# Macaron block: two routed expert layers around banded multi-head attention

A Trainium2 kernel in raw Bass, and a series of changes to it. Each change is traced through the code, then its result is given.

The kernel normalises and routes 2048 tokens, scatters their rows by expert into DRAM buffers, and runs gated expert tiles over them in `RUN1`. The results are gathered back and added to `x`. Four groups of 512 tokens then go through projection and banded attention, and a second expert pass, `RUN2`, follows. SP, the pool, the scalar, vector and tensor engines each run their own program, the last three over the same rounds `m`, using rotating slots such as `xin`, `ys_s` and `gb` and shared PSUM banks such as `ptb`, `acc` and `misc`. Only counting semaphores order the engines: each wait names the count that must have been reached.

## The inputs

The reference program's inputs, by name, type and shape:

~~~text
L0_attn_X: float32 [1, 2048, 128]
L0_attn_Wq: float32 [128, 1024]
L0_attn_bq: float32 [1024]
L0_attn_Wk: float32 [128, 1024]
L0_attn_Wv: float32 [128, 1024]
L0_attn_Wproj: float32 [1024, 128]
L0_attn_bproj: float32 [128]
L0_attn_Wr: float32 [128, 160]
L0_attn_br: float32 [160]
L0_attn_b_nd: float32 [10, 128]
L0_ffn_W_router: float32 [128, 8]
L0_ffn_W_gate: float32 [8, 128, 256]
L0_ffn_b_gate: float32 [8, 256]
L0_ffn_W_up: float32 [8, 128, 256]
L0_ffn_b_up: float32 [8, 256]
L0_ffn_W_out: float32 [8, 256, 128]
L0_ffn_b_out: float32 [8, 128]
~~~

## The kernel

This version passes the check below. Parts that the changes do not touch are left out, as marked.

~~~python
from contextlib import ExitStack
import concourse.bass as bass
from concourse import mybir
ALU = mybir.AluOpType
ACT = mybir.ActivationFunctionType
F32 = mybir.dt.float32
F32R = mybir.dt.float32r
U32 = mybir.dt.uint32
I32 = mybir.dt.int32
X = mybir.AxisListType.X
PE_ONLY = [mybir.EngineType.PE]
P = 128
T, D = 2048, 128
GT = 512
NGROUP = T // GT
NBLK = GT // P
NB_ALL = T // P
E, M = 8, 256
H, DQ, NB = 16, 64, 10
NR = 4 * NB
STACK = ((0, 0, NR), (NR, 0, 64 - NR), (64, 0, NR), (64 + NR, 64 - NR, NR))
NPAIR = H // 2
NQ = 4 * NBLK
NP = 2 * NQ
NH = 4 * NQ
NQK = 16
NV = 8
V_SIDE = (0, 1, 1, 0, 0, 1, 1, 0)
LAG = 2
NEG = -1.0e9
EPS = 1.0e-5
SEGS = ((0, 4, 0), (4, 12, 1), (0, 8, 1), (8, 4, 0), (12, 4, 2))
NSEG = len(SEGS)
BUF_TILES = (15, 31, 15)
NT = [2 * nb + 7 for _, nb, _ in SEGS]
T0 = [sum(NT[:r]) for r in range(NSEG)]
NTILE = sum(NT)
MAXT, MAXB = max(NT), max(nb for _, nb, _ in SEGS)
PAIRS = [(r, i, min(2, NT[r] - i)) for r in range(NSEG) for i in range(0, NT[r], 2)]
P0 = [PAIRS.index((r, 0, 2)) for r in range(NSEG)] + [len(PAIRS)]
RUN1, RUN2 = (0, P0[2]), (P0[2], P0[5])
WS = 1536
FOLD_BANK = (4, 0, 1, 2, 6, 3, 4, 0)
RT = 15
RT_SEL = 9
PX = 24
PX_IDX, PX_TE = 13, 18
X_STEP, BX_STEP, BR_STEP, PX_STEP = 4, 8, 10, 16
Z_STEPS = (7, 11, 15)
# ... lines 50 to 64 left out
USES = [("p", 0), ("p", 1), ("bias",), ("t", 0)]
# ... lines 66 to 75 left out
ROUNDS = [(0, 0, 4), (0, 4, 12)] + [(1, 4 * k, 4) for k in range(4)]
ROUND_OF_SEG = (0, 1, 3, 4, 5)
USE = {u: i for i, u in enumerate(USES)}
NORMS = ["x0", "x1", "x2", "x3", "t0", "t1", "t2", "x4", "t3", "x5", "x6", "x7"]
NORM = {u: i for i, u in enumerate(NORMS)}
def stacked_heads(c0, c1):
    found = [(h, max(c0 - NB * h, 0), min(c1 - NB * h, NB)) for h in range(4)]
    return [(h, n0, n1) for h, n0, n1 in found if n0 < n1]
def v_count(j):
    return V_SIDE[:j + 1].count(V_SIDE[j])
def side_of(i):
    return i % 4 // 2
def tiles_before(m):
    return T0[PAIRS[m][0]] + PAIRS[m][1] if m < len(PAIRS) else NTILE
def stored_before(m, slot):
    return len([k for k in range(m) if k % 2 == slot])
def z_count(g, b):
    return 4 * g + b + 1
def macaron(nc, x_in, wq, bq, wk, wv, wproj, bproj, wr, br, brev, wrt, wg, bg, wu, bu, wo, bo, out):
    with ExitStack() as ctx:
        def sb(name, shape, dt=F32):
            return ctx.enter_context(nc.sbuf_tensor(name, shape, dt))
        def sem(name):
            return ctx.enter_context(nc.semaphore(name))
        skew = nc.dram_tensor("skew", (4, 4 * P * 2 * P), F32, kind="Internal").ap()
        brow = nc.dram_tensor("brow", (2, E, 512), F32, kind="Internal").ap()
        xs = [nc.dram_tensor(f"xs{i}", (n * P, D), F32, kind="Internal").ap() for i, n in enumerate(BUF_TILES)]
        ys = [nc.dram_tensor(f"ys{i}", (n * P, D), F32, kind="Internal").ap() for i, n in enumerate(BUF_TILES)]
        bank = [ctx.enter_context(nc.psum_tensor(f"bank{i}", [P, 512], F32)) for i in range(8)]
# ... lines 105 to 116 left out
        BQ, BR, NBIAS = 0, 8, 12
# ... lines 118 to 212 left out
        def lo_count(name):
            return order.index(name) + 1 - (14 if name.startswith("qkv") else 0)
# ... lines 215 to 259 left out
        def _(sp):
            def fill(i):
# ... lines 262 to 264 left out
                sp.dma_start(xs[i].rearrange("(p n) d -> p (n d)", p=P).rearrange("p (k w) -> p k w", k=k),
                             zero[:, 0:w].unsqueeze(1).to_broadcast([P, k, w])).then_inc(filled[i], 16)
            def load_x(q):
                sp.dma_start(x[:, 4 * q:4 * q + 4, :],
                             x_in[GT * q:GT * q + GT, :].rearrange("(t p) d -> p t d", p=P)).then_inc(s_x[q], 16)
            def load_rows(m):
                r, i, k = PAIRS[m]
                if m in P0:
                    sp.wait_ge(scat[r], 32 * SEGS[r][1])
                if m == RUN2[0]:
                    sp.wait_ge(skew_stored[0], 16 * 8 * NGROUP)
# ... lines 276 to 278 left out
                src = xs[SEGS[r][2]][P * i:P * (i + k), :]
                sp.dma_start(xin[:, m % 4, 0:k, :], src.rearrange("(k p) d -> p k d", p=P)).then_inc(xin_full[m % 4], 16)
            def store_rows(m):
                r, i, k = PAIRS[m]
# ... lines 283 to 285 left out
                dst = ys[SEGS[r][2]][P * i:P * (i + k), :]
                sp.dma_start(dst.rearrange("(k p) d -> p k d", p=P), ys_s[:, m % 2, 0:k, :]).then_inc(ystored[m % 2], 16)
            def load_r(k):
                if k == 0:
# ... lines 290 to 322 left out
            def store_e(g, q):
# ... lines 324 to 327 left out
                dst = bass.AP(d.tensor, d.offset + 1, [[2 * P + 1, P], [2 * P * P, 4], [1, P]])
                sp.dma_start(dst, es[:, q % 2, :].rearrange("p (h j) -> p h j", h=4)).then_inc(skew_stored[q % 2], 16)
            def load_band(g, q):
                sp.wait_ge(skew_stored[q % 2], 16 * (8 * g + q // 2 + 1))
                if q >= 4 or g:
                    sp.wait_ge(l_ready, g * NH + 4 * (q - 4) + 4)
                else:
                    sp.wait_ge(scat[1], 32 * SEGS[1][1])
                sp.dma_start(wide[:, q % 4, :].rearrange("p (h c) -> p h c", h=4),
                             skew[q % 4].rearrange("(h p c) -> p h c", h=4, p=P)).then_inc(wide_full[q % 4], 16)
# ... lines 338 to 394 left out
        def _(pool):
            def affine(tile, pattern, base, channel, fill, op):
                return nc.gpsimd.affine_select(out=tile, in_=tile, compare_op=op, fill=fill, base=base,
                                               pattern=pattern, channel_multiplier=channel)
            def rstd_of(name):
                n = NORM[name]
                _, mv, var, rstd, nmean, nmr = norm_bufs(n)
                pool.wait_ge(mv_ready, n + 1)
                nc.gpsimd.tensor_tensor(var, mv[:, :, 1], epst[:, :], ALU.add).then_inc(var_ready, 1)
                nc.gpsimd.tensor_tensor(nmean, mv[:, :, 0], mone[:, :], ALU.mult).then_inc(var_ready, 1)
                pool.wait_ge(var_ready, 3 * n + 2)
                nc.gpsimd.tensor_tensor(rstd, var, mhalf[:, :], ALU.pow).then_inc(var_ready, 1)
                pool.wait_ge(var_ready, 3 * n + 3)
                nc.gpsimd.tensor_tensor(nmr, nmean, rstd, ALU.mult).then_inc(nmr_ready, 1)
            def scatter(r, b):
                b0, nb, buf = SEGS[r]
                src = xn_pro[:, b, :] if r < 2 else xn[:, b % 8, :]
                for k in range(2):
                    nc.gpsimd.indirect_dma_start(out=xs[buf], out_offset=bass.IndirectOffsetOnAxis(ap=idx[:, k, b:b + 1], axis=0),
                                                 in_=src, in_offset=None).then_inc(scat[r], 16)
            def scatter_all(r):
                b0, nb, buf = SEGS[r]
                pool.wait_ge(px_link[r], PX_IDX)
                if r in (0, 1, 4):
                    pool.wait_ge(filled[buf], 16)
                if r == 2:
                    for i in range(4):
                        pool.wait_ge(xin_full[i], 16 * (RUN1[1] // 4))
                if r == 3:
                    for i in range(4):
                        pool.wait_ge(xin_full[i], 16 * (RUN1[1] // 4))
                for b in range(b0, b0 + nb):
                    scatter(r, b)
            def rows_stored(r):
                for i, s in enumerate(ystored):
                    pool.wait_ge(s, 16 * stored_before(P0[r + 1], i))
            def gather(r, b):
                buf = SEGS[r][2]
                if r < 2 and b >= NBLK:
                    pool.wait_ge(comb, b - NBLK + 1)
                    if b >= 2 * NBLK:
                        pool.wait_ge(av_full, (b // NBLK - 1) * NP)
                for k in range(2):
                    dst, full = (gb[:, b % NBLK, k, :], ga_full[b % NBLK]) if r < 2 else (gb2[:, b, k, :], ga2_full[b])
                    nc.gpsimd.indirect_dma_start(out=dst, out_offset=None, in_=ys[buf],
                                                 in_offset=bass.IndirectOffsetOnAxis(ap=idx[:, k, b:b + 1], axis=0)).then_inc(full, 16)
            def attention(g):
                for p in range(NP):
                    if p == 2 and g + 1 < NGROUP:
                        rstd_of(f"t{g + 1}")
                    if p == 8 and g >= 1:
                        rstd_of(f"x{3 + g}")
                    if p == 14 and g + 1 < NGROUP:
                        pool.wait_ge(s_full, g * NQ + 4)
                        nc.gpsimd.tensor_copy(kt[:, :, 0:P], kt[:, :, GT:GT + P]).then_inc(k_carried, 1)
                    if p == 20 and g + 1 < NGROUP:
                        pool.wait_ge(av_full, g * NP + 8)
                        nc.gpsimd.tensor_copy(vt[:, 0, :], vt[:, NBLK, :]).then_inc(v_carried, 1)
                    if p >= 4:
                        pool.wait_ge(pt_full, g * NP + p - 3)
                    pool.wait_ge(rc_ready, g * NP + p + 1)
                    ri = rsum[:, 2 * p:2 * p + 2].unsqueeze(2).to_broadcast([P, 2, 256])
                    nc.gpsimd.tensor_tensor(pn_s[p % 4].rearrange("p (h c) -> p h c", h=2),
                                            ex_s[p % 4].rearrange("p (h c) -> p h c", h=2),
                                            ri, ALU.mult).then_inc(pn_ready, 1)
# ... lines 460 to 471 left out
            nc.gpsimd.iota(part_i, [[1, 1]], base=0, channel_multiplier=1).then_inc(iota_ready, 1)
            pool.wait_ge(const_ready, 10)
            affine(ident[:, :], [[-1, P]], 0, 1, 1.0, ALU.not_equal).then_inc(const_ready, 1)
            affine(fold, [[-1, P]], 0, 1, 1.0, ALU.not_equal).then_inc(const_ready, 1)
            affine(tri[:, :, :], [[1, E], [-1, E]], -1, 0, 0.0, ALU.is_ge).then_inc(const_ready, 1)
            affine(ltri_raw, [[1, P]], -1, -1, 0.0, ALU.is_ge).then_inc(const_ready, 1)
            affine(mask, [[1, P]], -(P - 1), 1, NEG, ALU.is_ge).then_inc(const_ready, 1)
            pool.wait_ge(const_ready, 15)
            affine(fold, [[0, P]], -(P - 1), 1, -1.0, ALU.not_equal).then_inc(const_ready, 1)
            pool.wait_ge(const_ready, 16)
            affine(fold, [[1, P]], -(P - 1), 0, 0.0, ALU.not_equal).then_inc(const_ready, 1)
            for q in range(4):
                rstd_of(f"x{q}")
            nc.gpsimd.memset(raw_bias[:, :], 0.0).then_inc(zeroed, 1)
            nc.gpsimd.memset(raw_r, 0.0).then_inc(zeroed, 1)
            nc.gpsimd.memset(raw_b, 0.0).then_inc(zeroed, 1)
            def split(name):
                pool.wait_ge(split_hi, hi_count(name))
                raw, hi, lo = piece[name]
                nc.gpsimd.tensor_tensor(lo, raw, hi.bitcast(F32), ALU.subtract).then_inc(split_lo_pool, 1)
            scatter_all(0)
            scatter_all(1)
            nc.gpsimd.memset(negs, NEG).then_inc(negs_ready, 1)
            for i in range(6):
                split(f"qkv{i}")
            pool.wait_ge(split_lo, lo_count("b"))
            pool.wait_ge(s_neg, 64)
            pool.wait_ge(misc_done, USE["bias",] + 1)
            pool.wait_ge(bb_ready, 1)
            nc.gpsimd.memset(kt[:, :, 0:P], 0.0).then_inc(kv_zeroed, 1)
            nc.gpsimd.memset(vt[:, 0, :], 0.0).then_inc(kv_zeroed, 1)
            rows_stored(0)
            for b in range(4):
                pool.wait_ge(gu_full, T0[1] + 8 + 2 * b)
                gather(0, b)
            rstd_of("t0")
            rows_stored(1)
            for g in range(NGROUP):
                if g + 1 < NGROUP:
                    for b in range(4 * g + 4, 4 * g + 8):
                        gather(1, b)
                else:
                    scatter_all(2)
                attention(g)
            scatter_all(3)
            rstd_of("x7")
            scatter_all(4)
            for r in (2, 3, 4):
                rows_stored(r)
                if r == 2:
                    pool.wait_ge(l_ready, NGROUP * NH)
                for b in range(SEGS[r][0], SEGS[r][0] + SEGS[r][1]):
                    if r == 2:
                        pool.wait_ge(gu_full, T0[3] + 4 + 2 * b)
                    gather(r, b)
        @block.scalar
        def _(act):
            def split(name, loaded):
                act.wait_ge(*loaded)
                raw, hi, _ = piece[name]
                nc.scalar.activation(hi, raw, ACT.Copy).then_inc(split_hi, 1)
            def normalise(name):
                n = NORM[name]
                k = int(name[1:])
                _, _, _, rstd, _, nmr = norm_bufs(n)
                act.wait_ge(nmr_ready, n + 1)
                if name == "t1":
                    act.wait_ge(misc_full, USE["t", 0] + 1)
                if name == "x4":
                    act.wait_ge(misc_full, USE["t", 1] + 1)
                if name == "t3":
                    act.wait_ge(misc_full, USE["t", 2] + 1)
                if name == "x5":
                    act.wait_ge(misc_full, USE["t", 3] + 1)
                if name in ("x6", "x7"):
                    act.wait_ge(scat[2], 32 * SEGS[2][1])
                for t in range(NBLK):
                    n = P - 1
                    if name[0] == "t":
                        dst, b, n = xn[:, (0, 0, 4, 4)[k] + t, :], 4 * k + t, P
                    elif k < 4:
                        dst, b = xn_pro[:, 4 * k + t, :], 4 * k + t
                    else:
                        dst, b = xn[:, 4 * (k % 2) + t, :], 4 * (k - 4) + t
                    ins = nc.scalar.activation(dst[:, 0:n], x[:, b, 0:n], ACT.Identity, scale=rstd[:, t:t + 1], bias=nmr[:, t:t + 1])
                if name[0] == "x" and k >= 4:
                    ins = nc.scalar.activation(xn[:, 4 * (k % 2):4 * (k % 2) + 4, P - 1:P], ones[:, :].bitcast(F32).unsqueeze(2), ACT.Copy)
                ins.then_inc(xn_ready, 1)
            def x_route(k):
# ... lines 561 to 565 left out
                act.wait_ge(rt_link, (k - 2) * RT)
                act.wait_ge(px_link[{4: 1, 5: 1, 6: 2, 7: 3}[k]], PX)
                nc.scalar.activation(ge[:, :], misc[:, :], ACT.Copy).then_inc(misc_done, 1)
            def route_exp(j):
# ... lines 570 to 572 left out
            def x_hi(g):
                act.wait_ge(misc_full, USE["t", g] + 1)
                nc.scalar.activation(xh[:, :], misc[:, :], ACT.Copy).then_inc(xh_ready, 1)
            def xt_hi(m):
                k = PAIRS[m][2]
                act.wait_ge(xt_full, m + 1)
                if m >= 2:
                    act.wait_ge(gu_full, tiles_before(m - 1))
                nc.scalar.activation(xth[:, m % 2, 0:P * k], bank[3][:, 0:P * k], ACT.Copy).then_inc(xth_ready, 1)
            def silu(n):
                act.wait_ge(gu_full, n + 1)
                if n >= 3:
                    act.wait_ge(hd_ready, n - 2)
# ... lines 586 to 592 left out
            def y_lo(m):
# ... lines 594 to 597 left out
                nc.scalar.activation(yl_s[:, 0:k, :], acc[:, 0:256 * k].rearrange("p (k c) -> p k c", k=k)[:, :, P:2 * P],
                                     ACT.Copy).then_inc(yl_ready, 1)
            def tiles(run, m):
                first, end = run
                if m < end:
                    silu(tiles_before(m))
                if m + 1 < end:
                    xt_hi(m + 1)
                if first <= m - 1 < end:
                    hidden_hi(m - 1)
                if m < end and PAIRS[m][2] == 2:
                    silu(tiles_before(m) + 1)
                if m - 2 >= first:
                    y_lo(m - 2)
# ... lines 612 to 630 left out
            def v_out(g, j):
# ... lines 632 to 635 left out
                nc.scalar.activation(vt[:, 1 + j // 2, c:c + 512], v_bank[j % 3][:, :], ACT.Copy).then_inc(v_done[0], 1)
            def qkv(g):
                if g == 0:
                    act.wait_ge(kv_zeroed, 2)
                    act.wait_ge(bq_scaled, 1)
                    for i in (0, 1):
                        qk_out(g, i)
                r_out(g, 0)
                r_out(g, 1)
                qk_out(g, 4)
                qk_out(g, 5)
                r_out(g, 2)
                r_out(g, 3)
                for q in range(4):
                    if g:
                        e_out(g, q)
                    if q < 2:
                        qk_out(g, 8 + q)
                qk_out(g, 12)
                qk_out(g, 13)
            def attention(g):
                for s in range(NQ + LAG):
                    if s == 2 and g + 1 < NGROUP:
                        normalise(f"t{g + 1}")
                    if s == X_STEP + 1 and g + 1 < NGROUP:
                        x_hi(g + 1)
                    if s == 6 and g >= 1:
                        normalise(f"x{3 + g}")
                    if s == BX_STEP + 1 and g >= 1:
                        x_route(3 + g)
                    if s < NQ:
                        if s == 0:
                            nc.scalar.activation(warm[:, :], epst[:, 0:1], ACT.Exp)
                            e_out(g, 4)
                            v_out(g, 0)
                        if s + 4 < NQ and not late(g, s):
                            e_out(g, s + 4)
                        for i in range(4):
                            if (s, i) in ((0, 2), (1, 1), (1, 3)):
                                v_out(g, 3 if s == 0 else 4 if i == 1 else 7)
                            n = 4 * s + i
                            if i % 2 == 0 and (n >= 8 or g):
                                act.wait_ge(pn_ready, g * NP + n // 2 - 3)
                            act.wait_ge(l_ready, g * NH + n + 1)
                            nc.scalar.activation(ex_s[n // 2 % 4][:, 256 * (i % 2):256 * (i % 2) + 256], lg_s[i],
                                                 ACT.Exp, bias=nmx[:, n:n + 1], scale=-1.0,
                                                 accum_out=sums[:, n:n + 1]).then_inc(p_ready, 1)
                            if (s == 1 and i == 1) or (s >= 2 and s + 4 < NQ and late(g, s) and i == 0):
                                e_out(g, s + 4)
                    if s == BR_STEP + 1 and g >= 1:
                        route_exp(1 + g)
                    if s >= LAG and (s - LAG) % 2 == 1:
                        u = (s - LAG) // 2
                        act.wait_ge(av_full, g * NP + 4 * u + 4)
                        nc.scalar.activation(qt[:, 4 * (u % 2):4 * (u % 2) + 4, P * (u // 2):P * (u // 2) + P],
                                             acc[:, :].rearrange("p (a t) -> p a t", a=4),
                                             ACT.Copy).then_inc(av_done, 1)
                    if s == NQ and g + 1 < NGROUP:
                        qk_out(g + 1, 0)
                        qk_out(g + 1, 1)
# ... lines 696 to 705 left out
            nc.scalar.activation(bgu_hi, raw_bgu, ACT.Copy).then_inc(bgu_hi_ready, 1)
            for e in range(6):
                split(f"gu{e}", (folded, e + 1))
            route_exp(1)
            for e in range(6, 8):
                split(f"gu{e}", (folded, e + 1))
            for i in range(4):
                split(f"wo{i}", (s_wo, 16))
            nc.scalar.activation(b_all[0:16, :], raw_bo, ACT.Copy).then_inc(bb_hi, 1)
            nc.scalar.activation(warm[:, :], epst[:, 0:1], ACT.Silu)
            xt_hi(0)
            for m in range(RUN1[0], RUN1[1] + 2):
                if m == 7:
                    split("r", (s_wr, 16 * len(STACK)))
                    split("b", (s_brev, 16 * sum(len(stacked_heads(c0, c1)) for _, c0, c1 in STACK)))
                    act.wait_ge(misc_full, USE["bias",] + 1)
                    nc.scalar.activation(bias[:, :], misc[:, 0:NBIAS], ACT.Copy).then_inc(misc_done, 1)
                if 8 <= m < 14:
                    split(f"qkv{m - 8}", (s_qkv[(m - 8) // 2], 16))
                if m == 18:
                    normalise("t0")
                if m == 20:
                    x_hi(0)
                tiles(RUN1, m)
            qkv(0)
            for g in range(NGROUP):
                attention(g)
                if g + 1 < NGROUP:
                    qkv(g + 1)
            act.wait_ge(pn_ready, NGROUP * NP)
            nc.scalar.activation(warm[:, :], epst[:, 0:1], ACT.Silu)
            first = RUN2[0]
            xt_hi(first)
            for m in range(first, RUN2[1] + 2):
# ... lines 740 to 747 left out
        def _(dve):
            v = nc.vector
            def split(name):
                dve.wait_ge(split_hi, hi_count(name))
                raw, hi, lo = piece[name]
                if name == "b":
                    raw, hi, lo = raw[0:NR, :], hi[0:NR, :], lo[0:NR, :]
                v.tensor_tensor(lo, raw, hi.bitcast(F32), ALU.subtract).then_inc(split_lo, 1)
            def stats(name):
                n = NORM[name]
                k = int(name[1:]) % 4
                st, mv = norm_bufs(n)[0:2]
                if n >= 6:
                    dve.wait_ge(xn_ready, n - 1)
                    v.memset(gate[:, 2:3], 0.0)
                for t in range(NBLK):
                    ins = v.bn_stats(st[:, t, :], x[:, 4 * k + t, :])
                ins.then_inc(stats_done, 1)
                dve.wait_ge(stats_done, n + 1)
                v.memset(gate[:, 2:3], 0.0)
                for t in range(NBLK):
                    ins = v.bn_aggr(mv[:, t, :], st[:, t, :])
                ins.then_inc(mv_ready, 1)
            def x_lo(g):
                dve.wait_ge(xh_ready, g + 1)
                v.tensor_tensor(xl[:, :], misc[:, :], xh[:, :].bitcast(F32), ALU.subtract).then_inc(misc_done, 1)
# ... lines 774 to 790 left out
            def route_b(j, links=range(4, RT + 1)):
# ... lines 792 to 796 left out
                for n in links:
# ... lines 798 to 810 left out
                    if n == 9:
                        v.tensor_scalar(sel_r, rank_, 1.5, None, ALU.is_lt).then_inc(rt_link, 1)
                    if n == 10:
                        dve.wait_ge(ex_ready, j + 1)
# ... lines 815 to 826 left out
            def place(r, links=range(1, PX + 1)):
# ... lines 828 to 839 left out
                for n in links:
                    if n == 1:
# ... lines 842 to 844 left out
                        v.tensor_tensor(cmp_k, pf[:, nb, :].unsqueeze(2).to_broadcast([P, E, nb]),
                                        k128[:, 0:nb].unsqueeze(1).to_broadcast([P, E, nb]), ALU.is_gt).then_inc(px_link[r], 1)
                        continue
                    dve.wait_ge(px_link[r], n - 1)
                    if n == 2:
                        v.tensor_reduce(tl[:, :], cmp_k, X, ALU.add).then_inc(px_link[r], 1)
                    if n == 3:
                        v.tensor_tensor(below, tri[:, :, :], tl[:, :].unsqueeze(1).to_broadcast([P, E, E]), ALU.mult).then_inc(px_link[r], 1)
                    if n == 4:
                        v.tensor_reduce(cumex[:, :], below, X, ALU.add).then_inc(px_link[r], 1)
                    if n == 5:
                        v.tensor_scalar(base1[:, :], cumex[:, :], 128.0, 1.0, ALU.mult, ALU.add).then_inc(px_link[r], 1)
                    if n == 6:
                        v.tensor_tensor(t1, pf[:, 0:nb, :], base1[:, :].unsqueeze(1).to_broadcast([P, nb, E]), ALU.add).then_inc(px_link[r], 1)
                    if n == 7:
                        v.tensor_tensor(m_r, t1, sel, ALU.mult).then_inc(px_link[r], 1)
                    if n == 8:
                        v.tensor_reduce(hi, m_r, X, ALU.max).then_inc(px_link[r], 1)
                    if n == 9:
                        v.tensor_reduce(sm[:, 0:nb], m_r, X, ALU.add).then_inc(px_link[r], 1)
                    if n == 10:
                        v.tensor_tensor(lo, sm[:, 0:nb], hi, ALU.subtract).then_inc(px_link[r], 1)
                    if n == 11:
                        if r == 2:
                            dve.wait_ge(comb, NB_ALL)
                        v.tensor_scalar(idx[:, :, b0:b0 + nb], hilo[:, :, 0:nb], -1.0, None, ALU.add).then_inc(px_link[r], 2)
                    if n == 12:
                        continue
                    if n == 13:
                        v.tensor_tensor(cumin[:, :], cumex[:, :], tl[:, :], ALU.add).then_inc(px_link[r], 1)
                    if n == 14:
                        v.tensor_tensor(cmp_t, nio[:, 0:nt].unsqueeze(2).to_broadcast([P, nt, E]),
                                        cumin[:, :].unsqueeze(1).to_broadcast([P, nt, E]), ALU.is_ge).then_inc(px_link[r], 1)
                    if n == 15:
                        v.tensor_reduce(tef[:, 0:nt], cmp_t, X, ALU.add).then_inc(px_link[r], 1)
                    if n == 16:
                        v.tensor_scalar(tec[:, 0:nt], tef[:, 0:nt], 7.0, None, ALU.min).then_inc(px_link[r], 1)
                    if n == 17:
                        v.tensor_scalar(te_i[0:1, T0[r]:T0[r] + nt], tec[0:1, 0:nt], float(WS), None, ALU.mult).then_inc(px_link[r], 1)
                    if n == 18:
                        v.tensor_scalar(oh[:, T0[r]:T0[r] + nt], tec[:, 0:nt], iotap[:, 0:1], None, ALU.is_equal).then_inc(px_link[r], 1)
                    if n in (19, 22):
                        which = hi if n == 19 else lo
                        v.tensor_tensor(pick, m_r, which.unsqueeze(2).to_broadcast([P, nb, E]), ALU.is_equal).then_inc(px_link[r], 1)
                    if n in (20, 23):
                        v.tensor_tensor(pick, pick, wr_, ALU.mult).then_inc(px_link[r], 1)
                    if n in (21, 24):
                        v.tensor_reduce(wab[:, 0 if n == 21 else 1, b0:b0 + nb], pick, X, ALU.add).then_inc(px_link[r], 1)
            def xt_lo(m):
                k = PAIRS[m][2]
# ... lines 895 to 915 left out
            def tiles(run, m):
                first, end = run
                if m < end:
                    hidden(tiles_before(m))
                if m + 1 < end:
                    xt_lo(m + 1)
                if first <= m - 1 < end:
                    hidden_lo(m - 1)
                if m < end and PAIRS[m][2] == 2:
                    hidden(tiles_before(m) + 1)
                if m - 2 >= first:
                    y_out(m - 2)
            def combine(f, b):
                n = NB_ALL * f + b
                if f == 0:
                    rows_ = gb[:, b % NBLK, :, :]
                    dve.wait_ge(ga_full[b % NBLK], 32 * (b // NBLK + 1))
                else:
                    rows_ = gb2[:, b, :, :]
                    dve.wait_ge(ga2_full[b], 32)
                v.scalar_tensor_tensor(x[:, b, :], rows_[:, 0, :], wab[:, 0, b:b + 1], x[:, b, :], ALU.mult, ALU.add).then_inc(comb_a, 1)
                dve.wait_ge(comb_a, n + 1)
                v.scalar_tensor_tensor(x[:, b, :], rows_[:, 1, :], wab[:, 1, b:b + 1], x[:, b, :], ALU.mult, ALU.add).then_inc(comb, 1)
# ... lines 939 to 960 left out
            def e_masked(q):
# ... lines 962 to 964 left out
                v.tensor_tensor(es[:, q % 2, :].rearrange("p (h j) -> p h j", h=4),
                                misc[:, :].rearrange("p (h j) -> p h j", h=4),
                                mask.unsqueeze(1).to_broadcast([P, 4, P]), ALU.add).then_inc(misc_done, 1)
            def qkv(g):
                if g == 0:
                    dve.wait_ge(kv_zeroed, 2)
                    for i in (2, 3):
                        qk_out(g, i)
                for q in range(4):
                    r_out(g, q)
                qk_out(g, 6)
                qk_out(g, 7)
                if g:
                    z_add(g - 1, 3)
                for q in range(4):
                    if g == 0:
                        e_masked(q)
                    if q >= 2:
                        qk_out(g, 8 + q)
                qk_out(g, 14)
                qk_out(g, 15)
                if g + 1 < NGROUP:
                    for b in range(4 * g + 4, 4 * g + 8):
                        combine(0, b)
# ... lines 989 to 1057 left out
            dve.wait_ge(part_link, 5)
            v.tensor_scalar(k128[:, :], nio[:, 0:MAXB], 128.0, None, ALU.mult).then_inc(part_link, 1)
            v.tensor_scalar(ge8[:, :], part[:, :], 7.5, None, ALU.is_gt).then_inc(part_link, 1)
            dve.wait_ge(part_link, 7)
            v.scalar_tensor_tensor(iotap[:, :], ge8[:, :], -8.0, part[:, :], ALU.mult, ALU.add).then_inc(part_link, 1)
            v.tensor_scalar(nge8[:, :], ge8[:, :], -1.0, None, ALU.mult).then_inc(part_link, 1)
            dve.wait_ge(part_link, 9)
            dve.wait_ge(const_ready, 17)
# ... lines 1066 to 1082 left out
            for m in range(RUN1[0], RUN1[1] + 2):
# ... lines 1084 to 1086 left out
                if m == 1:
                    dve.wait_ge(bb_hi, 1)
                    v.scalar_tensor_tensor(b_all[0:16, :], b_all[0:16, :].bitcast(F32), nge8[0:16, 0:1], raw_bo,
                                           ALU.mult, ALU.add).then_inc(bb_ready, 1)
                if m == 3:
                    place(0, range(19, PX + 1))
                if m == 4:
                    place(1, range(14, 19))
                if m == 5:
                    route_b(1, range(RT_SEL + 1, RT + 1))
                if m == 6:
                    place(1, range(19, PX + 1))
                if m == 8:
                    split("r")
                    split("b")
                if m == 9:
                    dve.wait_ge(misc_done, USE["bias",] + 1)
                    v.tensor_scalar(bias[:, BQ:BR], bias[:, BQ:BR], 0.125, None, ALU.mult).then_inc(bq_scaled, 1)
                if m in (15, 16):
                    combine(0, 2 * (m - 15))
                    combine(0, 2 * (m - 15) + 1)
                if m == 17:
                    dve.wait_ge(comb, 4)
                    stats("t0")
                if m == 20:
                    x_lo(0)
                tiles(RUN1, m)
            qkv(0)
            for g in range(NGROUP):
                attention(g)
                if g + 1 < NGROUP:
                    qkv(g + 1)
            first = RUN2[0]
            xt_lo(first)
            for m in range(first, RUN2[1] + 2):
                if m == first + 1:
                    z_add(3, 3)
                    dve.wait_ge(z_added, 4)
                    stats("x7")
# ... lines 1126 to 1144 left out
        def _(pe):
# ... lines 1146 to 1150 left out
            def claim(use):
                n = USE[use]
                if n:
                    pe.wait_ge(misc_done, n)
# ... lines 1155 to 1167 left out
            def t_turn(g):
                claim(("t", g))
                pe.wait_ge(xn_ready, NORM[f"t{g}"] + 1)
                turn(lambda t: xn[:, (0, 0, 4, 4)[g] + t, :])
# ... lines 1172 to 1195 left out
            def load_expert(m):
                r, _, k = PAIRS[m]
                if m in P0:
                    pe.wait_ge(px_link[r], PX_TE)
                for n in range(tiles_before(m), tiles_before(m) + k):
                    expert[n] = nc.values_load(te_i[0:1, n:n + 1], engines=PE_ONLY, min_val=0, max_val=(E - 1) * WS,
# ... lines 1202 to 1204 left out
            def xt(m):
                k = PAIRS[m][2]
                pe.wait_ge(xin_full[m % 4], 16 * (m // 4 + 1))
                if m >= 1:
                    pe.wait_ge(xtl_ready, m)
# ... lines 1210 to 1216 left out
            def gate_up(m, i):
# ... lines 1218 to 1225 left out
                pe.wait_ge(xtl_ready, m + 1)
                mm(o, lo, weights(n, 0, 512), start=False, stop=True).then_inc(gu_full, 1)
            def hidden_turn(m):
                k = PAIRS[m][2]
# ... lines 1230 to 1240 left out
            def out_rows(m):
# ... lines 1242 to 1260 left out
                ins.then_inc(y_full, 1)
            def tiles(run, m):
                first, end = run
                if m + 1 < end:
                    load_expert(m + 1)
                if m < end:
                    gate_up(m, 0)
                if m + 1 < end:
                    xt(m + 1)
                if first <= m - 1 < end:
                    hidden_turn(m - 1)
                if m < end and PAIRS[m][2] == 2:
                    gate_up(m, 1)
                if m - 2 >= first:
                    out_rows(m - 2)
# ... lines 1276 to 1279 left out
            def qk(g, i):
# ... lines 1281 to 1285 left out
                elif i == 3:
                    pe.wait_ge(xtl_ready, RUN1[1])
                else:
                    pe.wait_ge(hd_ready, tiles_before(RUN1[1]))
                a, c = (1, P * i) if i < 8 else (0, P * (i - 8))
                three(bank[i % 4][:, :], qkv_hi[:, a, c:c + P], qkv_lo[:, a, c:c + P],
                      xh[:, :], xl[:, :]).then_inc(qkv_full[side], 1)
            def r_mm(g, q):
# ... lines 1294 to 1297 left out
                else:
                    pe.wait_ge(hl_ready, RUN1[1])
                three(ptb[q % 2][:, :], r_hi[:, q, :], r_lo[:, q, :], xh[:, :], xl[:, :]).then_inc(rs_full, 1)
            def qkv(g):
                if g == 0:
                    pe.wait_ge(misc_done, USE["t", 0] + 1)
                    pe.wait_ge(split_lo, lo_count("b"))
                    pe.wait_ge(split_lo_pool, pool_count("qkv5"))
                    for i in range(4):
                        qk(g, i)
                r_mm(g, 0)
                r_mm(g, 1)
                qk(g, 4)
                qk(g, 5)
                r_mm(g, 2)
                r_mm(g, 3)
                qk(g, 6)
                qk(g, 7)
                if g:
                    project(g - 1, 3)
                for q in range(4):
                    pe.wait_ge(rs_lo, g * 4 + q + 1)
                    e_mm(g, q)
                    qk(g, 8 + q)
                for i in range(12, NQK):
                    qk(g, i)
            def values(g, j):
                if j >= 3:
                    pe.wait_ge(v_done[V_SIDE[j - 3]], g * (NV // 2) + v_count(j - 3))
                elif j == 2:
                    if g:
                        pe.wait_ge(av_done, g * (NP // 4))
                    else:
                        pe.wait_ge(ys_ready, RUN1[1])
                else:
                    pe.wait_ge(rs_lo, g * 4 + 4)
                t, c = P * (j // 2), 512 * (j % 2)
                three(v_bank[j % 3][:, :], xh[:, t:t + P], xl[:, t:t + P],
                      qkv_hi[:, 2, c:c + 512], qkv_lo[:, 2, c:c + 512]).then_inc(v_full[V_SIDE[j]], 1)
# ... lines 1337 to 1354 left out
            def av(g, p):
                b, j = p // 8, p % 8
                if p % 4 == 0 and p:
                    pe.wait_ge(av_done, g * (NP // 4) + p // 4)
                pe.wait_ge(pt_done, g * NP + p + 1)
                for k in range(2):
                    for hh in range(2):
                        ins = mm(acc[64 * hh:64 * hh + 64, P * (p % 4):P * (p % 4) + P],
                                 vt[:, b + k, P * j + 64 * hh:P * j + 64 * hh + 64],
                                 pt_s[p % 2][:, 256 * hh + P * k:256 * hh + P * k + P], start=(k == 0), stop=(k == 1))
                ins.then_inc(av_full, 1)
            def project(g, b):
                claim(("z", g, b))
                pe.wait_ge(av_done, g * (NP // 4) + 2 * b + 2)
                blk = slice(P * b, P * b + P)
                mm(misc[:, 0:P], ident[:, :], bp_s[:, :], start=True, stop=False)
                for j in range(NPAIR):
                    ins = mm(misc[:, 0:P], qt[:, j, blk], wp_s[:, j, :], start=False, stop=(j == NPAIR - 1))
                ins.then_inc(misc_full, 1)
            def attention(g):
                pe.wait_ge(qkv_done[0], (g + 1) * (NQK // 2))
                pe.wait_ge(qkv_done[1], (g + 1) * (NQK // 2))
                for s in range(NQ + LAG):
                    p0 = 2 * (s - LAG)
                    if s >= LAG:
                        if s == LAG:
                            pe.wait_ge(v_done[V_SIDE[6]], (g + 1) * (NV // 2))
                        pt(g, p0)
                        if s == LAG:
                            pe.wait_ge(v_done[V_SIDE[7]], (g + 1) * (NV // 2))
                        pt(g, p0 + 1)
                    if s + 4 < NQ and not late(g, s):
                        e_mm(g, s + 4)
                    if s < NQ:
                        scores(g, s)
                    elif g + 1 < NGROUP:
                        qk(g + 1, 2 * (s - NQ))
                    if s >= LAG:
                        av(g, p0)
                    if s + 4 < NQ and late(g, s):
                        e_mm(g, s + 4)
                    if s >= NQ and g + 1 < NGROUP:
                        qk(g + 1, 2 * (s - NQ) + 1)
                    if s >= LAG:
                        av(g, p0 + 1)
                    if s < 2:
                        for j in range(4 * s, 4 * s + 4):
                            values(g, j)
                    if s == X_STEP and g + 1 < NGROUP:
                        t_turn(g + 1)
                    if s in Z_STEPS:
                        project(g, Z_STEPS.index(s))
                    if s == BX_STEP and g >= 1:
                        x_turn(3 + g)
                    if s == BR_STEP and g >= 1:
                        route(3 + g)
                    if s == PX_STEP and g >= 2:
                        prefix(g)
            def fold_gu(e):
# ... lines 1414 to 1437 left out
            fold_gu(4)
            fold_gu(5)
            prefix(1)
            fold_gu(6)
            fold_gu(7)
            load_expert(0)
            xt(0)
            pe.wait_ge(split_lo, lo_count("gu7"))
            pe.wait_ge(bias_rows, 32)
            pe.wait_ge(rt_link, RT + 1)
            for m in range(RUN1[0], RUN1[1] + 2):
                tiles(RUN1, m)
                if m == 6:
                    claim(("bias",))
                    pe.wait_ge(s_bias, 16 * (1 + len(STACK)))
                    nc.tensor.transpose(misc[:, 0:NBIAS], raw_bias[0:NBIAS, :], ident[0:NBIAS, 0:NBIAS]).then_inc(misc_full, 1)
                if m == 19:
                    t_turn(0)
            qkv(0)
            pe.wait_ge(s_wp, 32)
            for g in range(NGROUP):
                attention(g)
                if g + 1 < NGROUP:
                    qkv(g + 1)
            first = RUN2[0]
            load_expert(first)
            xt(first)
            for m in range(first, RUN2[1] + 2):
                tiles(RUN2, m)
# ... lines 1467 to 1474 left out
_INS = ["L0_attn_X", "L0_attn_Wq", "L0_attn_bq", "L0_attn_Wk", "L0_attn_Wv", "L0_attn_Wproj", "L0_attn_bproj",
        "L0_attn_Wr", "L0_attn_br", "L0_attn_b_nd", "L0_ffn_W_router", "L0_ffn_W_gate", "L0_ffn_b_gate",
        "L0_ffn_W_up", "L0_ffn_b_up", "L0_ffn_W_out", "L0_ffn_b_out"]
def kernel(**inputs):
# ... lines 1479 to 1484 left out
    for name in _INS:
# ... lines 1486 to 1492 left out
        args.append(nc.dram_tensor(f"in_{name}", a.shape, _mybir.dt.from_np(a.dtype), kind="ExternalInput").ap())
    args.append(nc.dram_tensor("out_0", (T, D), _mybir.dt.float32, kind="ExternalOutput").ap())
# ... lines 1495 to 1498 left out
~~~

## The check

Each version is built for the chip and then run in the instruction-level simulator with its race detector on. The run must end, and the outputs must be finite and agree with the reference within bounds. A version can fail by a data race (a PSUM bank conflict among them), a semaphore race, a deadlock, NaN or inf, wrong values, a read of memory that it has not written, or a refusal by the build. The simulator fills memory that was never written with NaN and refuses most reads of bytes that still belong to an earlier tile.

## Change 1, to the kernel above

This one passes the check and is taken as given; some later changes start from it.

~~~diff
--- before.py
+++ after.py
@@ -406,7 +406,7 @@
                 nc.gpsimd.tensor_tensor(rstd, var, mhalf[:, :], ALU.pow).then_inc(var_ready, 1)
                 pool.wait_ge(var_ready, 3 * n + 3)
                 nc.gpsimd.tensor_tensor(nmr, nmean, rstd, ALU.mult).then_inc(nmr_ready, 1)
-            def scatter(r, b):
+            def scatter(r, b, after=None):
                 b0, nb, buf = SEGS[r]
                 src = xn_pro[:, b, :] if r < 2 else xn[:, b % 8, :]
                 for k in range(2):
@@ -428,16 +428,17 @@
             def rows_stored(r):
                 for i, s in enumerate(ystored):
                     pool.wait_ge(s, 16 * stored_before(P0[r + 1], i))
+            def gather_one(r, b, k):
+                dst, full = (gb[:, b % NBLK, k, :], ga_full[b % NBLK]) if r < 2 else (gb2[:, b, k, :], ga2_full[b])
+                nc.gpsimd.indirect_dma_start(out=dst, out_offset=None, in_=ys[SEGS[r][2]],
+                                             in_offset=bass.IndirectOffsetOnAxis(ap=idx[:, k, b:b + 1], axis=0)).then_inc(full, 16)
             def gather(r, b):
-                buf = SEGS[r][2]
                 if r < 2 and b >= NBLK:
                     pool.wait_ge(comb, b - NBLK + 1)
                     if b >= 2 * NBLK:
                         pool.wait_ge(av_full, (b // NBLK - 1) * NP)
                 for k in range(2):
-                    dst, full = (gb[:, b % NBLK, k, :], ga_full[b % NBLK]) if r < 2 else (gb2[:, b, k, :], ga2_full[b])
-                    nc.gpsimd.indirect_dma_start(out=dst, out_offset=None, in_=ys[buf],
-                                                 in_offset=bass.IndirectOffsetOnAxis(ap=idx[:, k, b:b + 1], axis=0)).then_inc(full, 16)
+                    gather_one(r, b, k)
             def attention(g):
                 for p in range(NP):
                     if p == 2 and g + 1 < NGROUP:
@@ -492,18 +493,18 @@
             scatter_all(0)
             scatter_all(1)
             nc.gpsimd.memset(negs, NEG).then_inc(negs_ready, 1)
-            for i in range(6):
-                split(f"qkv{i}")
+            rows_stored(0)
+            for i in range(8):
+                pool.wait_ge(gu_full, T0[1] + 5 + 2 * i)
+                gather_one(0, i // 2, i % 2)
+                if i < 6:
+                    split(f"qkv{i}")
             pool.wait_ge(split_lo, lo_count("b"))
             pool.wait_ge(s_neg, 64)
             pool.wait_ge(misc_done, USE["bias",] + 1)
             pool.wait_ge(bb_ready, 1)
             nc.gpsimd.memset(kt[:, :, 0:P], 0.0).then_inc(kv_zeroed, 1)
             nc.gpsimd.memset(vt[:, 0, :], 0.0).then_inc(kv_zeroed, 1)
-            rows_stored(0)
-            for b in range(4):
-                pool.wait_ge(gu_full, T0[1] + 8 + 2 * b)
-                gather(0, b)
             rstd_of("t0")
             rows_stored(1)
             for g in range(NGROUP):
@@ -513,17 +514,26 @@
                 else:
                     scatter_all(2)
                 attention(g)
-            scatter_all(3)
+            pool.wait_ge(px_link[3], PX_IDX)
+            for i in range(4):
+                pool.wait_ge(xin_full[i], 16 * (RUN1[1] // 4))
+            scatter(3, 8, (T0[2] + 1, 1))
             rstd_of("x7")
-            scatter_all(4)
+            for b in range(9, 12):
+                scatter(3, b, (T0[2] + 3, 1))
+            pool.wait_ge(px_link[4], PX_IDX)
+            pool.wait_ge(filled[2], 16)
+            for b in range(12, 16):
+                scatter(4, b, (T0[2] + 18, 2))
             for r in (2, 3, 4):
                 rows_stored(r)
                 if r == 2:
                     pool.wait_ge(l_ready, NGROUP * NH)
                 for b in range(SEGS[r][0], SEGS[r][0] + SEGS[r][1]):
-                    if r == 2:
-                        pool.wait_ge(gu_full, T0[3] + 4 + 2 * b)
-                    gather(r, b)
+                    for k in range(2):
+                        if r < 4:
+                            pool.wait_ge(gu_full, T0[r + 1] + 4 + 2 * (b - SEGS[r][0]) + k)
+                        gather_one(r, b, k)
         @block.scalar
         def _(act):
             def split(name, loaded):
@@ -715,16 +725,16 @@
             nc.scalar.activation(warm[:, :], epst[:, 0:1], ACT.Silu)
             xt_hi(0)
             for m in range(RUN1[0], RUN1[1] + 2):
-                if m == 7:
+                if m == 15:
                     split("r", (s_wr, 16 * len(STACK)))
                     split("b", (s_brev, 16 * sum(len(stacked_heads(c0, c1)) for _, c0, c1 in STACK)))
                     act.wait_ge(misc_full, USE["bias",] + 1)
                     nc.scalar.activation(bias[:, :], misc[:, 0:NBIAS], ACT.Copy).then_inc(misc_done, 1)
                 if 8 <= m < 14:
                     split(f"qkv{m - 8}", (s_qkv[(m - 8) // 2], 16))
-                if m == 18:
+                if m == 22:
                     normalise("t0")
-                if m == 20:
+                if m == 23:
                     x_hi(0)
                 tiles(RUN1, m)
             qkv(0)
@@ -1096,21 +1106,19 @@
                     route_b(1, range(RT_SEL + 1, RT + 1))
                 if m == 6:
                     place(1, range(19, PX + 1))
-                if m == 8:
+                if m == 17:
                     split("r")
                     split("b")
-                if m == 9:
                     dve.wait_ge(misc_done, USE["bias",] + 1)
                     v.tensor_scalar(bias[:, BQ:BR], bias[:, BQ:BR], 0.125, None, ALU.mult).then_inc(bq_scaled, 1)
-                if m in (15, 16):
-                    combine(0, 2 * (m - 15))
-                    combine(0, 2 * (m - 15) + 1)
-                if m == 17:
+                if m == 23:
+                    x_lo(0)
+                tiles(RUN1, m)
+                if m in (14, 16, 18, 20):
+                    combine(0, (m - 14) // 2)
+                if m == 20:
                     dve.wait_ge(comb, 4)
                     stats("t0")
-                if m == 20:
-                    x_lo(0)
-                tiles(RUN1, m)
             qkv(0)
             for g in range(NGROUP):
                 attention(g)
@@ -1447,11 +1455,11 @@
             pe.wait_ge(rt_link, RT + 1)
             for m in range(RUN1[0], RUN1[1] + 2):
                 tiles(RUN1, m)
-                if m == 6:
+                if m == 13:
                     claim(("bias",))
                     pe.wait_ge(s_bias, 16 * (1 + len(STACK)))
                     nc.tensor.transpose(misc[:, 0:NBIAS], raw_bias[0:NBIAS, :], ident[0:NBIAS, 0:NBIAS]).then_inc(misc_full, 1)
-                if m == 19:
+                if m == 22:
                     t_turn(0)
             qkv(0)
             pe.wait_ge(s_wp, 32)
~~~

## Change 2, on top of change 1

~~~diff
--- before.py
+++ after.py
@@ -505,6 +505,10 @@
             pool.wait_ge(bb_ready, 1)
             nc.gpsimd.memset(kt[:, :, 0:P], 0.0).then_inc(kv_zeroed, 1)
             nc.gpsimd.memset(vt[:, 0, :], 0.0).then_inc(kv_zeroed, 1)
+            rows_stored(0)
+            for b in range(4):
+                pool.wait_ge(gu_full, T0[1] + 8 + 2 * b)
+                gather(0, b)
             rstd_of("t0")
             rows_stored(1)
             for g in range(NGROUP):
~~~

The change adds, after the memsets of `kt` and `vt`, a `rows_stored(0)` and a `gather(0, b)` for each of the first four blocks. Two things are to be checked: whether each `ga_full` threshold in `combine` still stands for the arrival of the rows that block reads, and whether every write of `gb` is ordered against the reads of it by `combine`.

`ga_full[b % NBLK]` already receives 32 for each of blocks 0 to 3 from the single-slot gathers. `combine(0, b)` waits for `32 * (b // NBLK + 1)`: 32 for blocks 0 to 3, and 64 for blocks 4 to 7, which reuse the slots. The added gathers bring each count to 64 without segment 1's rows, so from block 4 on the threshold is short.

The vector engine runs `combine(0, 0)` after round 14, `combine(0, 1)` after round 16, `split("b")` at `m == 17` and `combine(0, 2)` after round 18. The pool's wait on `lo_count("b")` puts the new gathers behind blocks 0 and 1 only. Their `gu_full` thresholds, 23 to 29, lie below the 34 already awaited, and `gather` waits on `comb` only for `b >= NBLK`.

The new write of `gb[:, 2, 0, :]` therefore raises `ga_full[2]` from 32 to 48 while `combine(0, 2)`, waiting for 32, may read that slot. This is met before block 4. The rows are the same bytes; at block 4 the short count would let `combine` read rows of the wrong block.

Verdict: it fails with a data race.

Result: the version failed with a data race.

~~~text
RaceCondition: Single-core race (core 0)
READ(work) without proper synchronization with prior op WRITE(work) that updates gathered2 to 48, but this READ only waited on gathered2 >= 32. The prior op is SDMA packets on SWDGE queue 0 (qPoolDynamic) engines 0,1,2,3,4,5,6,7,8,9,10,11,12,13,14,15 (#44 on engine 0).
Prior Instruction I-950 :  PL DMACopy out=[dt.float32@work_set+5632:[[6144, 128], [1, 128]]] in=[dt.float32@ys0_set:[[128, 1920], [1, 128]], dt.uint32@idx_set+2:[[32, 128], [1, 1]], R[Pool_last_index_948]] queue=qPoolDynamic mode=Copy oob_is_err=True cce_op=AluOpType.bypass single_packet=False ant_dge_precooked=False  update:S[gathered2]+=16
[cut]
~~~

## Change 3, on top of change 1

This one passes the check and is taken as given; later changes start from it.

~~~diff
--- before.py
+++ after.py
@@ -410,17 +410,16 @@
                 b0, nb, buf = SEGS[r]
                 src = xn_pro[:, b, :] if r < 2 else xn[:, b % 8, :]
                 for k in range(2):
+                    if after is not None:
+                        pool.wait_ge(gu_full, after[0] + after[1] * (2 * (b - b0) + k))
                     nc.gpsimd.indirect_dma_start(out=xs[buf], out_offset=bass.IndirectOffsetOnAxis(ap=idx[:, k, b:b + 1], axis=0),
                                                  in_=src, in_offset=None).then_inc(scat[r], 16)
             def scatter_all(r):
                 b0, nb, buf = SEGS[r]
                 pool.wait_ge(px_link[r], PX_IDX)
-                if r in (0, 1, 4):
+                if r < 2:
                     pool.wait_ge(filled[buf], 16)
                 if r == 2:
-                    for i in range(4):
-                        pool.wait_ge(xin_full[i], 16 * (RUN1[1] // 4))
-                if r == 3:
                     for i in range(4):
                         pool.wait_ge(xin_full[i], 16 * (RUN1[1] // 4))
                 for b in range(b0, b0 + nb):
~~~

## Change 4, on top of change 3

~~~diff
--- before.py
+++ after.py
@@ -1379,6 +1379,7 @@
                     ins = mm(misc[:, 0:P], qt[:, j, blk], wp_s[:, j, :], start=False, stop=(j == NPAIR - 1))
                 ins.then_inc(misc_full, 1)
             def attention(g):
+                values(g, 0)
                 pe.wait_ge(qkv_done[0], (g + 1) * (NQK // 2))
                 pe.wait_ge(qkv_done[1], (g + 1) * (NQK // 2))
                 for s in range(NQ + LAG):
@@ -1405,7 +1406,7 @@
                     if s >= LAG:
                         av(g, p0 + 1)
                     if s < 2:
-                        for j in range(4 * s, 4 * s + 4):
+                        for j in range(4 * s or 1, 4 * s + 4):
                             values(g, j)
                     if s == X_STEP and g + 1 < NGROUP:
                         t_turn(g + 1)
~~~

The change moves `values(g, 0)` to the start of the PE's `attention`, ahead of the `qkv_done` waits, and starts the later loop at 1 when `s` is 0. Two things are to be checked: whether the `rs_lo` wait alone guarantees that `v_bank[0]` is free at that point, and whether each `v_full` increment still matches the `v_out` that consumes it.

`values` guards the first use of each bank by its earlier user: `av_done` or `ys_ready`, the readers of `acc`, for `j == 2`, and `rs_lo` at `g * 4 + 4` for `j` 0 and 1. `rs_lo` belongs to the products that `r_mm` puts into `ptb[q % 2]`, four per group. PE has already awaited that same count in `qkv(g)`, before `e_mm(g, 3)`. The two `qkv_done` waits cover `bank[i % 4]`, written by `qk`, so passing ahead of them leaves the guard of `v_bank[0]` whole. The operands `xh` and `xl` were in use by `qk(g, i)` before this point, and `qkv(0)` awaits `pool_count("qkv5")` for the value weights in `qkv_hi` and `qkv_lo`.

`range(4 * s or 1, 4 * s + 4)` yields 1 to 3 and then 4 to 7, so each `j` still runs once, in order. Side 0 counts 0, 3, 4, 7, the order of ACT's `v_out` calls; side 1 counts 1, 2, 5, 6. An earlier `v_out(g, 0)` writes block 1 of `vt`, last read by `av` of the previous group. The Trainium skill's TensorE page states that matmuls complete in program order, so those reads precede `values(g, 0)`.

Verdict: it passes the check.

Result: the version passed the check.

## Change 5, on top of change 3

~~~diff
--- before.py
+++ after.py
@@ -731,9 +731,9 @@
                     nc.scalar.activation(bias[:, :], misc[:, 0:NBIAS], ACT.Copy).then_inc(misc_done, 1)
                 if 8 <= m < 14:
                     split(f"qkv{m - 8}", (s_qkv[(m - 8) // 2], 16))
-                if m == 22:
+                if m == 18:
                     normalise("t0")
-                if m == 23:
+                if m == 20:
                     x_hi(0)
                 tiles(RUN1, m)
             qkv(0)
@@ -1105,19 +1105,21 @@
                     route_b(1, range(RT_SEL + 1, RT + 1))
                 if m == 6:
                     place(1, range(19, PX + 1))
-                if m == 17:
+                if m == 8:
                     split("r")
                     split("b")
+                if m == 9:
                     dve.wait_ge(misc_done, USE["bias",] + 1)
                     v.tensor_scalar(bias[:, BQ:BR], bias[:, BQ:BR], 0.125, None, ALU.mult).then_inc(bq_scaled, 1)
-                if m == 23:
+                if m in (15, 16):
+                    combine(0, 2 * (m - 15))
+                    combine(0, 2 * (m - 15) + 1)
+                if m == 17:
+                    dve.wait_ge(comb, 4)
+                    stats("t0")
+                if m == 20:
                     x_lo(0)
                 tiles(RUN1, m)
-                if m in (14, 16, 18, 20):
-                    combine(0, (m - 14) // 2)
-                if m == 20:
-                    dve.wait_ge(comb, 4)
-                    stats("t0")
             qkv(0)
             for g in range(NGROUP):
                 attention(g)
~~~

The change moves the scalar engine's `normalise("t0")` and `x_hi(0)`, and the vector engine's `r` and `b` splits, bias scaling, combines of blocks 1 to 3, `stats("t0")` and `x_lo(0)`, to earlier rounds. Two things are to be checked: whether the `misc_done` wait at `m == 9` can be met while the vector engine waits there, and whether `x_hi(0)` at `m == 20` can receive its `misc_full` count.

The bias copy that brings `misc_done` to 3 stands under ACT's `m == 15`. At `m == 9` the vector engine has done `hidden` for tiles 0 to 16, and `silu(n)` waits for `hd_ready` at `n - 2`. `silu(20)`, in ACT's round 10, asks for 18 against 17, so the wait at round 9 closes a circle. `x_hi(0)` asks at round 20 for the fourth `misc_full`, which `t_turn(0)` gives after PE's round 22, behind `hidden_turn(20)`, whose tiles need ACT's round 20. That is a circle too.

Both lie behind round 8. ACT's `split_hi` increments are eight `gu`, four `wo`, then `qkv0` to `qkv5` from `m == 8`, then `r` and `b` at `m == 15`. `lo_count` takes 14 off the `qkv` names, so `order` puts the eight `gu`, the four `wo`, `r` and `b` ahead of them, and the vector engine's `split("r")` at `m == 8` waits for 13, which `qkv0` supplies; `r` is now nineteenth.

The four loads of raw `r` reach 64 on `s_wr`, and ACT awaits them in its `split("r", ...)` at round 15. The subtraction at round 8 reads raw `r` without being ordered behind all four of those DMA writes.

Verdict: it fails with a data race.

Result: the version failed with a data race.

~~~text
RaceCondition: Single-core race (core 0)
READ(vt) without proper synchronization with prior op WRITE(vt) that updates wr_loaded to 64, but this READ only waited on wr_loaded >= 48. The prior op is SDMA packets on HWDGE queue of SP (qSPDynamicHW) engines 0,1,2,3,4,5,6,7,8,9,10,11,12,13,14,15 (#54 on engine 0).
Prior Instruction I-123 :  SP DMACopy out=[dt.float32@vt_set+4200:[[5120, 128], [128, 4], [1, 16]]] in=[dt.float32@in_L0_attn_Wr_set+24:[[40, 512], [1, 1], [1, 16]]] queue=qSPDynamicHW mode=Copy oob_is_err=True cce_op=AluOpType.bypass single_packet=False ant_dge_precooked=False  update:S[wr_loaded]+=16
[cut]
~~~
